# A change to a kernel

A Trainium2 kernel in raw Bass. Each change is traced through the code before it is run; then its result is given, and at the end why.

## The inputs

From the reference program:

~~~python
kernel_name = 'mk_decoder_preln_d1_seqx_r8_5eba38'
~~~

The reference program's inputs, by name, type and shape:

~~~text
x: float32 [2, 256, 512]
ctx_4096: float32 [2, 512, 512]
L0_attn_norm_w: float32 [512]
L0_attn_in_proj_w: float32 [18560, 512]
L0_attn_conv_w: float32 [10240, 4]
L0_attn_conv_b: float32 [10240]
L0_attn_dt_bias: float32 [128]
L0_attn_A_log: float32 [128]
L0_attn_Dp: float32 [128]
L0_attn_gnorm_w: float32 [8192]
L0_attn_out_proj_w: float32 [512, 8192]
L0_xattn_x1_scale: float32 [1]
L0_xattn_x1_zp: float32 [1]
L0_xattn_x2_scale: float32 [1]
L0_xattn_x2_zp: float32 [1]
L0_ffn_W: float32 [512, 512]
L0_ffn_b: float32 [512]
L0_ffn_A: float32 [512, 32]
L0_ffn_Bmat: float32 [32, 512]
L0_ffn_LiMEs: float32 [8, 32]
~~~

## The kernel

This version passes the check below. Parts that the changes do not touch are left out, as marked.

~~~python
import concourse.bass as bass
from concourse import mybir
from contextlib import ExitStack
D = 512
B, S = 2, 256
T = B * S
P = 128
TT = T // P
KT = D // P
HEADS, HD, GROUPS = 128, 64, 8
INNER = HEADS * HD
PAIRS = INNER // P
PPG = PAIRS // GROUPS
TAPS = 4
W_IN = 2 * KT * P
W_ALL = W_IN + D
N_PAR = 8
BC_W = 2 * KT * P
BC_ROW = BC_W + 2 * (TAPS + 1)
CTX = 512
EXPERTS, RANK = 8, 32
GATE = RANK + EXPERTS
MJ = S + P
EPS, EPS_RMS, EPS_G = 1e-5, 1e-5, 1e-5
CENTRE = 128.0
ROUND = 1.5 * 2.0 ** 23
OUT_SCALE = 16.0 / RANK
WARM_UP = 40
EARLY = 92
FILL = 10
NEVER = -3.0e38
def late(count):
    return not isinstance(count, int) or count > 0
def build(nc, x_d, ctx_d, wdt_d, dtpar_d, normw_d, wmain_d, wpar_d, wbc_d, quant_d, wffn_d, ffnb_d,
          gate_d, bmat_d, limes_d, limest_d, out_d):
    f32, f32r, bf16 = mybir.dt.float32, mybir.dt.float32r, mybir.dt.bfloat16
    ALU, ACT, AX = mybir.AluOpType, mybir.ActivationFunctionType, mybir.AxisListType
    ds = bass.ds
    with ExitStack() as ctx:
        def sb(name, shape, dt=f32):
            return ctx.enter_context(nc.sbuf_tensor(name, shape, dt))
        def sem(name):
            return ctx.enter_context(nc.semaphore(name))
        cs_dram = nc.dram_tensor("cs_rows", [HEADS, T], f32).ap()
        acc = sb("acc", [P, TT, D])
# ... lines 46 to 83 left out
        stats = sb("stats", [P, TT, 6])
        mv = sb("mv", [P, TT, 2])
        qpar = sb("qpar", [P, 4])
        qinv = sb("qinv", [P, 2])
# ... lines 88 to 93 left out
        bmat_sb = sb("bmat_sb", [RANK, D])
        minus = sb("minus", [2, P], f32r)
        ctx_first = sb("ctx_first", [P, D], bf16)
        wffn_hi = sb("wffn_hi", [P, 2 * D], f32r)
        wffn_lo = sb("wffn_lo", [P, 2 * D], f32r)
        gate_raw = sb("gate_raw", [P, KT, GATE])
        lnv = sb("lnv", [P, 2, TT])
        lnr = sb("lnr", [P, 2, TT])
        shiftq = sb("shiftq", [P, TT])
        biasb = sb("biasb", [P, D])
        limes = sb("limes", [EXPERTS, RANK])
        limesT = sb("limesT", [RANK, EXPERTS])
        ffn_small = sb("ffn_small", [P, 9, B, EXPERTS])
        ffn_one = sb("ffn_one", [P, 8, TT])
        normed = decay[:].rearrange("p r b h m -> p (r b h m)")[:, 0:TT * D].rearrange("p (t d) -> p t d", t=TT)
        rows = csx[:].rearrange("p r b h m -> p (r b h m)").rearrange("p (n t) -> p n t", t=T)
        wdt = rows[:, 0, :]
        wdt_hi, wdt_lo = y_hi[:, 0, :], y_lo[:, 0, :]
        dtT, csT = rows[:, 3, :], rows[:, 4, :]
        size, onep, rest, above, onesT = rows[:, 1, :], rows[:, 2, :], rows[:, 5, :], sqacc[:], v[:]
        qscaled, ctxsum = rows[:, 0:TT, :], rows[:, TT:TT + B, :]
        qT = hidT[:].rearrange("p r t -> p (r t)").bitcast(bf16).rearrange("p (t d) -> p t d", t=TT)
        identb = sb("identb", [P, P], bf16)
# ... lines 117 to 128 left out
        def ctxq(n):
            return ctx_raw[:, n - 1, :].bitcast(bf16)[:, 0:D] if n else ctx_first[:]
        def wffn(k, lower):
            if k < 2:
                return (wbc_lo if lower else wbc_hi)[:, k * D:(k + 1) * D]
            return (wffn_lo if lower else wffn_hi)[:, (k - 2) * D:(k - 1) * D]
        ps_out = ctx.enter_context(nc.psum_tensor("ps_out", [P, TT, D], f32))
        ps_h = ctx.enter_context(nc.psum_tensor("ps_h", [P, T], f32))
        ps_z = ctx.enter_context(nc.psum_tensor("ps_z", [P, T], f32))
        ps_y = ctx.enter_context(nc.psum_tensor("ps_y", [P, T], f32))
        ps_t = ctx.enter_context(nc.psum_tensor("ps_t", [P, T], f32))
        work = (ps_h, ps_z, ps_y, ps_t)
        expo, logs = ps_out[:, 2, :], ps_out[:, 3, :]
        x_in = [sem(f"x_in{t}") for t in range(TT)]
# ... lines 143 to 159 left out
        pool_sq, pool_rstd = sem("pool_sq"), sem("pool_rstd")
        act_ctx, dve_ctx, dve_half = sem("act_ctx"), sem("dve_ctx"), sem("dve_half")
        c_mm, c_sum, r_sum, out_tile = sem("c_mm"), sem("c_sum"), sem("r_sum"), sem("out_tile")
        bst_done, bstlo_done = sem("bst_done"), sem("bstlo_done")
        ffn_split, ffn_low = sem("ffn_split"), sem("ffn_low")
        ln_step, ln_var, ln_root, ln_out = sem("ln_step"), sem("ln_var"), sem("ln_root"), sem("ln_out")
        q_shift, q_scaled, q_whole = sem("q_shift"), sem("q_scaled"), sem("q_whole")
        c_low, c_two, c_minus = sem("c_low"), sem("c_two"), sem("c_minus")
        dve_sq, ln_last, n_full, n_lo_pool = sem("dve_sq"), sem("ln_last"), sem("n_full"), sem("n_lo_pool")
        q_tr, q_copy = sem("q_tr"), sem("q_copy")
        x_mm, x_add, n_tr, n_hi, n_lo = sem("x_mm"), sem("x_add"), sem("n_tr"), sem("n_hi"), sem("n_lo")
        g_other, z_copy = sem("g_other"), sem("z_copy")
        g_mm, g_copy, bias_row = sem("g_mm"), sem("g_copy"), sem("bias_row")
        mix_dve, mix_act, mix_pe = sem("mix_dve"), sem("mix_act"), sem("mix_pe")
        d_mm, y_done, h_turned = sem("d_mm"), sem("y_done"), sem("h_turned")
        def slots(eng, slot):
            for k in range(PPG):
                slot(eng, k, 0, k, True, False)
            with eng.Fori(1, GROUPS - 1) as g:
                for k in range(PPG):
                    slot(eng, PPG * g + k, g, k, False, False)
            for k in range(PPG):
                slot(eng, PPG * (GROUPS - 1) + k, GROUPS - 1, k, False, True)
        block = ctx.enter_context(nc.Block())
        @block.sync
        def _(eng):
            for t in range(0, TT, 2):
                eng.dma_start(acc[:, t, :], x_d[t // 2, (t % 2) * P:(t % 2 + 1) * P, :]).then_inc(x_in[t], 16)
            eng.dma_start(wdt, wdt_d).then_inc(wdt_in, 16)
            eng.dma_start(normw[:], normw_d).then_inc(pre_in, 16)
# ... lines 190 to 232 left out
            for t in range(TT):
                eng.wait_ge(y_done, t + 1)
                eng.dma_start(out_d[t // 2, (t % 2) * P:(t % 2 + 1) * P, :], acc[:, t, :]).then_inc(stored, 16)
            eng.wait_ge(stored, 16 * TT)
        @block.gpsimd
        def _(eng):
# ... lines 239 to 242 left out
            eng.wait_ge(pre_dve, DVE_VAR)
            eng.tensor_tensor(lnr[:, 0, :], lnv[:, 0, :], half_neg[:], ALU.pow).then_inc(pre_pool, 1)
            eng.tensor_tensor(rstd[:], ms[:], half_neg[:], ALU.pow).then_inc(pre_pool, 1)
            def split_in(r4, r2):
                eng.tensor_scalar(win_hi[:, r2, :], w_raw[:, r4, 0:W_IN], 1.0, 0.0, ALU.mult,
                                  ALU.add).then_inc(hi_win, 1)
            def split_out(r4):
                eng.tensor_scalar(wout_hi[:, r4, :], w_raw[:, r4, W_IN:W_ALL], 1.0, 0.0,
                                  ALU.mult, ALU.add).then_inc(pool_wout, 1)
            def lower_in(r4, r2, n):
                eng.wait_ge(hi_win, n)
                eng.tensor_tensor(win_lo[:, r2, :], w_raw[:, r4, 0:W_IN], win_hi[:, r2, :].bitcast(f32),
                                  ALU.subtract).then_inc(low_win, 1)
            def lower_out(r4, n):
                eng.wait_ge(pool_wout, n)
                eng.tensor_tensor(wout_lo[:, r4, :], w_raw[:, r4, W_IN:W_ALL], wout_hi[:, r4, :].bitcast(f32),
                                  ALU.subtract).then_inc(low_wout, 1)
            def lower_bc(n):
                eng.wait_ge(hi_wbc, n)
                eng.tensor_tensor(wbc_lo[:], bc_raw[:, 0:BC_W], wbc_hi[:].bitcast(f32),
                                  ALU.subtract).then_inc(low_wbc, 1)
            eng.wait_ge(w_in[0], 32)
            lower_bc(1)
# ... lines 266 to 276 left out
            def own_sums(s, r2):
                eng.tensor_copy(cs_own[:, r2], cs_tok[:, :, ds(2 * s, 2)]).then_inc(pool_own, 1)
            never = eng.to_reg(NEVER)
            def select(r2):
                blocks = csx[:, r2].rearrange("p b h m -> p (b h) m")
                for to, at in ((0, 0), (S, P)):
                    eng.affine_select(out=blocks[:, :, to:to + P], in_=blocks[:, :, at:at + P],
                                      compare_op=ALU.is_ge, fill=never, base=0, pattern=[[0, 2 * B], [1, P]],
                                      channel_multiplier=-1).then_inc(pool_sel, 1)
# ... lines 286 to 368 left out
            eng.wait_ge(ffn_split, 1)
            eng.tensor_tensor(wffn_lo[:], bc_raw[:, 0:BC_W], wffn_hi[:].bitcast(f32), ALU.subtract).then_inc(ffn_low, 1)
            eng.wait_ge(dve_ms, GROUPS)
            eng.tensor_tensor(rstd[:, 0:1], ms[:, 0:1], half_neg[:, 0:1], ALU.pow).then_inc(pool_rstd, 1)
            eng.tensor_tensor(rstd[:, 1:TT], ms[:, 1:TT], half_neg[:, 1:TT], ALU.pow).then_inc(pool_rstd, 1)
            def root(r, t):
                eng.wait_ge(ln_var, TT * r + t + 1)
                eng.tensor_tensor(lnr[:, r, t:t + 1], lnv[:, r, t:t + 1], half_neg[:, 0:1],
                                  ALU.pow).then_inc(ln_root, 1)
            def norm(t):
                eng.wait_ge(ln_root, TT + t + 1)
                eng.tensor_scalar(normed[:, t, :], acc[:, t, :], mv[:, t, 0:1], lnr[:, 1, t:t + 1],
                                  ALU.subtract, ALU.mult).then_inc(ln_out, 1)
            def n_lower(t):
                eng.wait_ge(n_hi, t + 1)
                eng.tensor_tensor(xT_lo[:, t, :], xT[:, t, :], xT_hi[:, t, :].bitcast(f32),
                                  ALU.subtract).then_inc(n_lo_pool, 1)
            def two_rows(b):
                eng.wait_ge(c_low, b + 1)
                eng.tensor_tensor(row_two[:, b, :], row_low[:, b, :].bitcast(f32), ctxsum[0:2, b, :],
                                  ALU.subtract).then_inc(c_two, 1)
            def whole(t):
                eng.wait_ge(q_scaled, t + 1)
                eng.tensor_scalar(qscaled[:, t, :], qscaled[:, t, :], 255.0, ROUND, ALU.min, ALU.add).then_inc(q_whole, 1)
            two_rows(0)
            root(0, 0)
            two_rows(1)
            root(0, 1)
            whole(0)
            root(0, 2)
            whole(1)
            root(0, 3)
            whole(2)
            whole(3)
            root(1, 0)
            norm(0)
            root(1, 1)
            root(1, 2)
            root(1, 3)
            n_lower(2)
            n_lower(3)
        @block.scalar
        def _(eng):
            for t in range(1, TT, 2):
                eng.dma_start(acc[:, t, :], x_d[t // 2, (t % 2) * P:(t % 2 + 1) * P, :]).then_inc(x_in[t], 16)
            eng.wait_ge(wdt_in, 16)
            eng.activation(wdt_hi, wdt, ACT.Copy).then_inc(pre_act, 1)
            eng.wait_ge(bc_in, 16)
            eng.activation(wbc_hi[:], bc_raw[:, 0:BC_W], ACT.Copy).then_inc(hi_wbc, 1)
            for t in range(1, TT, 2):
                eng.wait_ge(pre_dve, DVE_NMR)
                eng.activation(normed[:, t, :], acc[:, t, :], ACT.Identity, bias=resid[:, 2, t:t + 1],
                               scale=lnr[:, 0, t:t + 1]).then_inc(pre_act, 1)
            eng.wait_ge(w_in[0], 32)
            eng.activation(win_hi[:, 0, :], w_raw[:, 0, 0:W_IN], ACT.Copy).then_inc(hi_win, 1)
# ... lines 424 to 433 left out
            def tap_bc(which, g, bank, out):
                base = BC_W + which * (TAPS + 1)
                eng.wait_ge(pe_bc, 2 * g + which + 1)
                if late(2 * g):
                    eng.wait_ge(act_bc, 2 * g + which)
                eng.activation(out, bank[:], ACT.Identity, bias=bc_raw[:, base + TAPS:base + TAPS + 1],
                               scale=bc_raw[:, base + TAPS - 1:base + TAPS]).then_inc(act_tapbc, 1)
            def silu_bc(which, g, src):
                eng.wait_ge(dve_convbc, 6 * g + 3 * which + 3)
                if late(2 * g):
                    eng.wait_ge(pe_cb, 2 * g)
                eng.activation(bcT[:, which, :], src, ACT.Silu).then_inc(act_bc, 1)
            def tap(s, g, k):
                r4 = k % 4
                eng.wait_ge(pe_hid, s + 1)
                eng.wait_ge(w_in[r4], 32 * (2 * g + k // 4 + 1))
                if late(s):
                    eng.wait_ge(act_hid, s)
                eng.activation(conv[:], ps_h[:], ACT.Identity, bias=par[:, k, 4:5],
                               scale=par[:, k, 3:4]).then_inc(act_tap, 1)
# ... lines 454 to 508 left out
            def decays(s, k):
                r2 = k % 2
                eng.wait_ge(pool_own, s + 1)
                eng.wait_ge(pool_sel, 2 * s + 2)
                if late(s - 1):
                    eng.wait_ge(pe_y, s - 1)
                for b in range(B):
                    for h in range(2):
                        for t, lo, n in ((2 * b, 0, S), (2 * b + 1, S, P)):
                            done = eng.activation(decay[:, r2, b, h, lo:lo + n], csx[:, r2, b, h, lo:lo + n],
                                                  ACT.Exp, bias=cs_own[:, r2, t, h:h + 1])
                done.then_inc(act_exp, 1)
            def hidden(s, k):
                eng.wait_ge(dve_conv, 3 * s + 3)
                if late(s - 1):
                    eng.wait_ge(dve_v, s - 1)
                eng.activation(hidT[:, k % 2, :], conv[:], ACT.Silu).then_inc(act_hid, 1)
            def gates(s, k):
                eng.wait_ge(pe_gate, s + 1)
                if late(s - 1):
                    eng.wait_ge(dve_yg, s - 1)
                eng.activation(gate[:, k % 2, :], ps_z[:], ACT.Silu).then_inc(act_gate, 1)
            def scale_context(n):
                if not late(n):
                    eng.wait_ge(ctx_in, 16)
                    eng.wait_ge(dve_half, 11)
                eng.activation(ctx_raw[:, ds(n, 1), :], ctx_raw[:, ds(n, 1), :], ACT.Identity, bias=qpar[:, 3:4],
                               scale=qinv[:, 1:2]).then_inc(act_ctx, 1)
            def upper_y(s, k):
                q2 = k % 2
                if late(s - 3):
                    eng.wait_ge(pe_out, s - 3)
                eng.activation(y_hi[:, q2, :], yg[:, q2, :], ACT.Copy,
                               scale=par[:, (k - 2) % PPG, 6:7]).then_inc(act_yhi, 1)
            def square(s, g, k, first):
                if not (first and k < 5):
                    gs, ks = (g, max(k - 4, 0)) if k >= 3 else (g - 1, k - 4 + PPG)
                    eng.wait_ge(pool_sq, (PPG - 1) * gs + ks)
                eng.activation(sq[:, 2 if k == 2 else k % 2, :], yg[:, k % 2, :], ACT.Square).then_inc(act_sq, 1)
            def finish_y(s, g, k, first):
                eng.wait_ge(dve_yg, s - 1)
                upper_y(s, k)
                square(s, g, k, first)
# ... lines 552 to 554 left out
            def column_sums(b):
                eng.wait_ge(c_mm, b + 1)
                eng.wait_ge(act_exp, PAIRS)
                eng.activation(ctxsum[0:2, b, :], work[1 + 2 * b][0:2, :], ACT.Identity, bias=qcon[0:2, 3:4],
                               scale=qcon[0:2, 0:1]).then_inc(c_sum, 1)
            def low_row(b):
                eng.wait_ge(c_sum, b + 1)
                eng.wait_ge(pe_gate, PAIRS)
                eng.activation(row_low[:, b, :], ctxsum[0:2, b, :], ACT.Copy, scale=ident[0:2, 1:2]).then_inc(c_low, 1)
            def scaled(t):
                eng.wait_ge(q_shift, t + 1)
                eng.wait_ge(act_exp, PAIRS)
                eng.activation(qscaled[:, t, :], acc[:, t, :], ACT.Relu, bias=shiftq[:, t:t + 1],
                               scale=lnr[:, 0, t:t + 1]).then_inc(q_scaled, 1)
            def q_turned(t):
                eng.wait_ge(q_tr, t + 1)
                eng.wait_ge(dve_v, PAIRS)
                eng.activation(qT[:, t, :], ps_out[:, t, :], ACT.Identity, bias=unround[:]).then_inc(q_copy, 1)
            def row_sums(t):
                eng.wait_ge(x_mm, t + 1)
                eng.activation(rowsum[:, t:t + 1], ps_out[:, t, D // 2:D // 2 + 1], ACT.Copy,
                               scale=qcon[:, 5:6]).then_inc(r_sum, 1)
            def n_copy(t):
                eng.wait_ge(n_tr, t + 1)
                eng.wait_ge(low_wout, PAIRS)
                eng.activation(xT[:, t, :], ps_out[:, t, :], ACT.Copy).then_inc(n_full, 1)
            def n_upper(t):
                eng.wait_ge(n_full, t + 1)
                eng.activation(xT_hi[:, t, :], xT[:, t, :], ACT.Copy).then_inc(n_hi, 1)
            def anchor_copy(t):
                eng.wait_ge(g_mm, t + 1)
                eng.activation(halves[:, t, :, 1], ps_out[0:GATE, t, 0:P // 2], ACT.Copy).then_inc(g_copy, 1)
            def other_copy(t):
                eng.wait_ge(g_other, t + 1)
                eng.activation(halves[0:RANK, t, :, 0], ps_out[0:RANK, t, P // 2:P], ACT.Copy).then_inc(z_copy, 1)
            column_sums(0)
            column_sums(1)
# ... lines 592 to 603 left out
            q_turned(0)
            scaled(2)
            q_turned(1)
            scaled(3)
            q_turned(2)
            row_sums(0)
            row_sums(1)
            q_turned(3)
            row_sums(2)
            row_sums(3)
            n_copy(0)
            n_upper(0)
            anchor_copy(0)
            n_copy(1)
            n_upper(1)
            n_copy(2)
            anchor_copy(1)
            n_copy(3)
            anchor_copy(2)
            anchor_copy(3)
            n_upper(2)
            n_upper(3)
            other_copy(0)
            other_copy(1)
            eng.wait_ge(mix_dve, MIX_LOGITS)
            eng.activation(ffn_small[:, 3], ffn_small[:, 2], ACT.Exp).then_inc(mix_act, 1)
            eng.wait_ge(mix_dve, MIX_THRESH)
            eng.activation(ffn_small[:, 6], ffn_small[:, 5], ACT.Exp, scale=-2.0).then_inc(mix_act, 1)
            other_copy(2)
            other_copy(3)
            eng.wait_ge(mix_pe, 3)
            eng.activation(wT, ps_out[0:EXPERTS, 1, 0:T // 2], ACT.Copy).then_inc(mix_act, 1)
            for b in range(B):
                half = slice(b * S, (b + 1) * S)
                eng.wait_ge(mix_dve, MIX_ZP + b)
                eng.activation(zst[0:RANK, half], zp[:, half], ACT.Copy).then_inc(mix_act, 1)
                eng.activation(zst[RANK:2 * RANK, half], zp[:, half], ACT.Copy).then_inc(mix_act, 1)
        @block.vector
        def _(eng):
            n_pre = [0]
            def pre(ins):
                n_pre[0] += 1
                ins.then_inc(pre_dve, 1)
# ... lines 647 to 650 left out
            for t in range(TT):
                eng.wait_ge(x_in[t], 16)
                pre(eng.bn_stats(stats[:, t, :], acc[:, t, :]))
                eng.wait_ge(pre_dve, n_pre[0])
                pre(eng.bn_aggr(mv[:, t, :], stats[:, t, :]))
            eng.wait_ge(pre_dve, n_pre[0])
            pre(eng.tensor_scalar(lnv[:, 0, :], mv[:, :, 1], 1.0 + EPS_RMS, EPS * EPS_RMS, ALU.mult, ALU.add))
            pre(eng.tensor_scalar(ms[:], mv[:, :, 1], EPS, None, ALU.add))
            assert n_pre[0] == DVE_VAR
            eng.wait_ge(pre_act, 1)
            pre(eng.tensor_tensor(wdt_lo, wdt, wdt_hi.bitcast(f32), ALU.subtract))
            eng.wait_ge(pre_pool, POOL_LNR)
            pre(eng.scalar_tensor_tensor(out=resid[:, 2, :], in0=mv[:, :, 0], scalar=-1.0, in1=lnr[:, 0, :],
                                         op0=ALU.mult, op1=ALU.mult))
            assert n_pre[0] == DVE_NMR
            for t in range(0, TT, 2):
                pre(eng.tensor_scalar(normed[:, t, :], acc[:, t, :], mv[:, t, 0:1], lnr[:, 0, t:t + 1],
                                      ALU.subtract, ALU.mult))
            assert n_pre[0] == DVE_H
            eng.wait_ge(pre_pool, POOL_RSTD)
            pre(eng.tensor_scalar(resid[:, 0, :], rstd[:], 1.0, None, ALU.add))
            pre(eng.scalar_tensor_tensor(out=resid[:, 1, :], in0=mv[:, :, 0], scalar=-1.0, in1=rstd[:],
                                         op0=ALU.mult, op1=ALU.mult))
            assert n_pre[0] == DVE_RES
# ... lines 675 to 686 left out
            def convolve(out, src, w, done, count):
                src_b = src.rearrange("p (b t) -> p b t", b=B)
                out_b = out.rearrange("p (b t) -> p b t", b=B)
                for n, back in enumerate((1, 2, 3)):
                    if n:
                        eng.wait_ge(done, count + n)
                    eng.scalar_tensor_tensor(out=out_b[:, :, back:], in0=src_b[:, :, 0:S - back],
                                             scalar=w[:, TAPS - 1 - back:TAPS - back], in1=out_b[:, :, back:],
                                             op0=ALU.mult, op1=ALU.add).then_inc(done, 1)
            def conv_group(which, g, bank, out):
                base = BC_W + which * (TAPS + 1)
                eng.wait_ge(act_tapbc, 2 * g + which + 1)
                convolve(out, bank[:], bc_raw[:, base:base + TAPS], dve_convbc, 6 * g + 3 * which)
# ... lines 700 to 764 left out
            def mask(s, g, k):
                eng.wait_ge(act_exp, s)
                if k == 1:
                    eng.wait_ge(dve_cb, 2 * g + 2)
                q2 = (k - 1) % 2
                eng.tensor_tensor(decay[:, q2], decay[:, q2], cbm[:].unsqueeze(2).broadcast_to([P, B, 2, MJ]),
                                  ALU.mult).then_inc(dve_m, 1)
            def conv_hidden(s, k):
                eng.wait_ge(act_tap, s + 1)
                convolve(conv[:], ps_h[:], par[:, k, 0:TAPS], dve_conv, 3 * s)
            def constants():
# ... lines 776 to 782 left out
                eng.tensor_tensor(qcon[:, 4:5], qpar[:, 0:1], qpar[:, 0:1], ALU.mult).then_inc(dve_half, 1)
                eng.memset(unround[:], -(ROUND + CENTRE)).then_inc(dve_half, 1)
                eng.memset(onesf[:], 1.0).then_inc(dve_half, 1)
                eng.wait_ge(dve_half, 9)
# ... lines 787 to 790 left out
            def quantise_context(n):
                x = ctx_raw[:, ds(n, 1), :]
                halves = ctx_raw[:].bitcast(bf16)
                eng.wait_ge(act_ctx, n + 1)
                eng.tensor_scalar(x, x, 0.0, 255.0, ALU.max, ALU.min).then_inc(dve_ctx, 1)
                eng.wait_ge(dve_ctx, 2 * n + 1)
                out = halves[:, ds(n - 1, 1), 0:D] if late(n) else ctx_first[:].unsqueeze(1)
                eng.tensor_scalar(out, x, ROUND, -(ROUND + CENTRE), ALU.add, ALU.add).then_inc(dve_ctx, 1)
            def scale_hidden(s, k):
                q2 = (k - 1) % 2
                eng.wait_ge(pe_tr, s)
                if late(s - 2):
                    eng.wait_ge(pe_y, s - 2)
                own = dt_tok[:, :, ds(2 * (s - 1), 2)].unsqueeze(3).broadcast_to([P, TT, 2, HD])
                eng.tensor_tensor(hid_dt[:, q2].rearrange("p t (h c) -> p t h c", h=2),
                                  ps_t[:].rearrange("p (t h c) -> p t h c", t=TT, h=2), own,
                                  ALU.mult).then_inc(dve_hiddt, 1)
            def combine(s, k):
                combine_skip(s, k)
                combine_gate(s, k)
            def combine_skip(s, k):
                eng.wait_ge(pe_y, s - 1)
                eng.wait_ge(act_hid, s - 1)
                if late(s - 2):
                    eng.wait_ge(dve_yg, s - 2)
                eng.scalar_tensor_tensor(out=v[:], in0=hidT[:, k % 2, :], scalar=par[:, (k - 2) % PPG, 5:6],
                                         in1=ps_y[:], op0=ALU.mult, op1=ALU.add).then_inc(dve_v, 1)
            def combine_gate(s, k):
                eng.wait_ge(act_gate, s - 1)
                if late(s - 3):
                    eng.wait_ge(dve_ylo, s - 3)
                eng.wait_ge(dve_v, s - 1)
                eng.tensor_tensor(yg[:, k % 2, :], v[:], gate[:, k % 2, :], ALU.mult).then_inc(dve_yg, 1)
            def lower_y(s, k):
                q2 = k % 2
                eng.wait_ge(act_yhi, s - 1)
                eng.scalar_tensor_tensor(out=y_lo[:, q2, :], in0=yg[:, q2, :],
                                         scalar=par[:, (k - 2) % PPG, 6:7],
                                         in1=y_hi[:, q2, :].bitcast(f32), op0=ALU.mult,
                                         op1=ALU.subtract).then_inc(dve_ylo, 1)
            def mean_squares(g):
                eng.wait_ge(pe_ss, g + 1)
                eng.tensor_scalar(ms[:], ps_t[:, 0:TT], 1.0 / (INNER // GROUPS), EPS_G, ALU.mult,
                                  ALU.add).then_inc(dve_ms, 1)
            def add_group(g):
                eng.wait_ge(pool_rstd, g + 1)
                eng.wait_ge(pe_out, PPG * (g + 1))
                for t in range(TT):
                    add_tile(t)
            def add_tile(t):
                eng.scalar_tensor_tensor(out=acc[:, t, :], in0=ps_out[:, t, :], scalar=rstd[:, t:t + 1],
                                         in1=acc[:, t, :], op0=ALU.mult, op1=ALU.add).then_inc(dve_acc, 1)
            slots(eng, slot)
            mask(PAIRS, GROUPS, 0)
# ... lines 845 to 857 left out
            eng.scalar_tensor_tensor(out=y_last_lo, in0=yg[:, 1, :], scalar=par[:, PPG - 1, 6:7],
                                     in1=y_last_hi.bitcast(f32), op0=ALU.mult, op1=ALU.subtract).then_inc(dve_ylo, 1)
            def last_group(t):
                eng.wait_ge(out_tile, t + 1)
                eng.wait_ge(pool_rstd, GROUPS + min(t, 1))
                add_tile(t)
                eng.wait_ge(dve_acc, TT * (GROUPS - 1) + t + 1)
            def moments(r, t):
                eng.bn_stats(stats[:, t, :], acc[:, t, :]).then_inc(ln_step, 1)
            def spread(r, t):
                eng.wait_ge(ln_step, 2 * (TT * r + t) + 1)
                eng.bn_aggr(mv[:, t, :], stats[:, t, :]).then_inc(ln_step, 1)
                eng.wait_ge(ln_step, 2 * (TT * r + t) + 2)
                eng.tensor_scalar(lnv[:, r, t:t + 1], mv[:, t, 1:2], EPS, None if r else qcon[:, 4:5], ALU.add,
                                  *(() if r else (ALU.mult,))).then_inc(ln_var, 1)
            def offset(t):
                eng.wait_ge(ln_root, t + 1)
                eng.scalar_tensor_tensor(out=shiftq[:, t:t + 1], in0=mv[:, t, 0:1], scalar=lnr[:, 0, t:t + 1],
                                         in1=qpar[:, 1:2], op0=ALU.mult, op1=ALU.subtract,
                                         reverse1=True).then_inc(q_shift, 1)
            def cross(t):
                eng.wait_ge(x_mm, t + 1)
                eng.scalar_tensor_tensor(out=acc[:, t, :], in0=work[t][:], scalar=qcon[:, 2:3],
                                         in1=acc[:, t, :], op0=ALU.mult, op1=ALU.add).then_inc(x_add, 1)
            def second(t):
                eng.wait_ge(x_add, t + 1)
                moments(1, t)
                spread(1, t)
            def norm(t):
                eng.wait_ge(ln_root, TT + t + 1)
                eng.tensor_scalar(normed[:, t, :], acc[:, t, :], mv[:, t, 0:1], lnr[:, 1, t:t + 1],
                                  ALU.subtract, ALU.mult).then_inc(ln_last, 1)
            def n_lower(t):
                eng.wait_ge(n_hi, t + 1)
                eng.tensor_tensor(xT_lo[:, t, :], xT[:, t, :], xT_hi[:, t, :].bitcast(f32),
                                  ALU.subtract).then_inc(n_lo, 1)
            last_group(0)
            moments(0, 0)
            spread(0, 0)
            last_group(1)
            moments(0, 1)
            offset(0)
            spread(0, 1)
            last_group(2)
            moments(0, 2)
            offset(1)
            spread(0, 2)
            last_group(3)
            moments(0, 3)
            offset(2)
            spread(0, 3)
            cross(0)
            offset(3)
            second(0)
            cross(1)
            second(1)
            cross(2)
            second(2)
            norm(1)
            cross(3)
            second(3)
            norm(2)
            norm(3)
            n_lower(0)
            n_lower(1)
            eng.wait_ge(out_tile, TT)
            eng.tensor_scalar(zst[stack_end, :], ones[stack_end, 0:1].broadcast_to([2, T]), -1.0, None,
                              ALU.mult).then_inc(bias_row, 1)
            eng.wait_ge(bst_done, 3)
            eng.scalar_tensor_tensor(out=bst[stack_end, :], in0=bst[stack_end, :].bitcast(f32),
                                     scalar=ident[stack_end, 3 * RANK + 1:3 * RANK + 2], in1=biasb[stack_end, :],
                                     op0=ALU.mult, op1=ALU.subtract).then_inc(bias_row, 1)
            n_mix = [0]
            def mix(ins):
                n_mix[0] += 1
                ins.then_inc(mix_dve, 1)
            def settle():
                eng.wait_ge(mix_dve, n_mix[0])
# ... lines 936 to 985 left out
            eng.wait_ge(bst_done, 1)
            eng.tensor_tensor(bst[RANK:2 * RANK, :], bmat, bst[0:RANK, :].bitcast(f32), ALU.subtract).then_inc(bstlo_done, 1)
            eng.wait_ge(mix_pe, 4)
            eng.wait_ge(z_copy, TT)
            for b in range(B):
                half = slice(b * S, (b + 1) * S)
# ... lines 992 to 1007 left out
        def _(eng):
            mm = nc.tensor.matmul
            def tr(out, src, n=P):
                return nc.tensor.transpose(out, src, ident[:n, :n])
            def keep_up(bank, n):
                for _ in range(n):
                    mm(bank[:, 0:P], identb[:], identb[:], start=True, stop=True)
# ... lines 1015 to 1027 left out
            def project(out, w_hi, w_lo, done):
                n = 0
                for w, h in ((w_hi, hT_hi), (w_hi, hT_lo), (w_lo, hT_hi)):
                    for k in range(KT):
                        last = mm(out, w[:, k * P:(k + 1) * P], h[:, k, :], start=n == 0, stop=n == 3 * KT - 1)
                        n += 1
                last.then_inc(done, 1)
# ... lines 1035 to 1045 left out
            def start_up():
                project(ps_y[:], wbc_hi[:, KT * P:], wbc_lo[:, KT * P:], pe_bc)
                eng.wait_ge(pre_dve, DVE_CS)
                for n, src in enumerate((dtT, csT)):
                    for t in range(TT):
                        last = tr(ps_out[:, n, t * P:(t + 1) * P], src[:, t * P:(t + 1) * P])
                    last.then_inc(pre_pe, 1)
# ... lines 1053 to 1091 left out
            def turn(s, r2):
                eng.wait_ge(act_hid, s + 1)
                for t in range(TT):
                    done = tr(ps_t[:, t * P:(t + 1) * P], hidT[:, r2, t * P:(t + 1) * P])
                done.then_inc(pe_tr, 1)
# ... lines 1097 to 1118 left out
            def products_of_bc(g, upper, lower):
                eng.wait_ge(act_bc, 2 * g + 2)
                for b, bank in ((1, upper), (0, lower)):
                    q = b * S
                    mm(bank[:, 0:S], bcT[:, 0, q:q + P], bcT[:, 1, q:q + S], start=True, stop=True)
                    mm(bank[:, S:MJ], bcT[:, 0, q + P:q + S], bcT[:, 1, q + P:q + S], start=True,
                       stop=True).then_inc(pe_cb, 1)
# ... lines 1126 to 1138 left out
            def project_out(s, g, k, tiles=range(TT)):
                pair, q2, q4 = (k - 3) % PPG, (k - 3) % 2, (k - 3) % 4
                eng.wait_ge(dve_ylo, s - 2)
                for t in tiles:
                    if k == 3 and late(TT * g):
                        eng.wait_ge(dve_acc, TT * (g - 1) + t + 1)
                    for n, (y, w) in enumerate(((y_hi, wout_hi), (y_hi, wout_lo), (y_lo, wout_hi))):
                        done = mm(ps_out[:, t, :], y[:, q2, t * P:(t + 1) * P], w[:, q4, :],
                                  start=pair == 0 and n == 0, stop=pair == PPG - 1 and n == 2)
                if tiles[-1] == TT - 1:
                    done.then_inc(pe_out, 1)
            def sum_channels(s, g):
                eng.wait_ge(pool_sq, (PPG - 1) * (g + 1))
                eng.wait_ge(dve_hiddt, s)
                for t in range(TT):
                    done = mm(ps_t[:, t:t + 1], sqacc[:, t * P:(t + 1) * P], ones[:], start=True, stop=True)
                done.then_inc(pe_ss, 1)
            slots(eng, slot)
            def column_products(b):
                for k in range(KT):
                    done = mm(work[1 + 2 * b][:], onesb[:], ctxq(b * KT + k), start=k == 0, stop=k == KT - 1)
                done.then_inc(c_mm, 1)
            def column_of_squares(n, src):
                for t in range(TT):
                    done = mm(ps_h[:, n * TT + t:n * TT + t + 1], src[:, t * P:(t + 1) * P], ones[:], start=True, stop=True)
                return done
            def last_two(t):
                last4 = (PAIRS - 1) % 4
                eng.wait_ge(act_yhi, PAIRS)
                mm(ps_out[:, t, :], y_last_hi[:, t * P:(t + 1) * P], wout_hi[:, last4, :], start=False, stop=False)
                mm(ps_out[:, t, :], y_last_hi[:, t * P:(t + 1) * P], wout_lo[:, last4, :], start=False, stop=False)
                eng.wait_ge(dve_ylo, PAIRS)
                mm(ps_out[:, t, :], y_last_lo[:, t * P:(t + 1) * P], wout_hi[:, last4, :], start=False,
                   stop=True).then_inc(out_tile, 1)
# ... lines 1173 to 1196 left out
            def products(out, lower, upper, t, passes=(0, 1, 2)):
                for n in passes:
                    x, part = ((xT_hi, upper), (xT_hi, lower), (xT_lo, upper))[n]
                    for k in range(KT):
                        mm(out, x[:, t, k * P:(k + 1) * P], part(k), start=n == 0 and k == 0,
                           stop=n == 2 and k == KT - 1)
            def turn_rounded(t):
                eng.wait_ge(q_whole, t + 1)
                eng.wait_ge(dve_acc, TT * (GROUPS - 1) + t + 1)
                for k in range(KT):
                    done = tr(ps_out[:, t, k * P:(k + 1) * P], qscaled[:, t, k * P:(k + 1) * P])
                done.then_inc(q_tr, 1)
            def cross(t):
                eng.wait_ge(q_copy, t + 1)
                for k in range(KT):
                    turned = qT[:, t, k * P:(k + 1) * P]
                    mm(work[t][:], turned, ctxq(t // 2 * KT + k), start=False, stop=k == KT - 1)
                    done = mm(ps_out[:, t, D // 2:D // 2 + 1], turned, onesb[:, 0:1], start=k == 0, stop=k == KT - 1)
                done.then_inc(x_mm, 1)
            def context_row(t):
                b = t // 2
                eng.wait_ge(c_minus, 1)
                eng.wait_ge(c_two, b + 1)
                mm(work[t][:], minus[:], row_two[:, b, :], start=True, stop=False)
            def turn_normed(t):
                if t == 0:
                    eng.wait_ge(ln_out, 1)
                else:
                    eng.wait_ge(ln_last, t)
                eng.wait_ge(r_sum, t + 1)
                for k in range(KT):
                    done = tr(ps_out[:, t, k * P:(k + 1) * P], normed[:, t, k * P:(k + 1) * P])
                done.then_inc(n_tr, 1)
            def anchor_columns(t):
                eng.wait_ge(n_full, t + 1)
                for k in range(KT):
                    done = mm(ps_out[0:GATE, t, 0:P // 2], gate_raw[:, k, :], xT[:, t, k * P + 1:(k + 1) * P:2],
                              start=k == 0, stop=k == KT - 1)
                done.then_inc(g_mm, 1)
            def other_columns(t):
                eng.wait_ge(g_copy, TT)
                for k in range(KT):
                    done = mm(ps_out[0:RANK, t, P // 2:P], gate_raw[:, k, 0:RANK], xT[:, t, k * P:(k + 1) * P:2],
                              start=k == 0, stop=k == KT - 1)
                done.then_inc(g_other, 1)
            def ffn(t, passes=(0, 1, 2)):
                eng.wait_ge(x_add, t + 1)
                eng.wait_ge(ffn_low, 1)
                eng.wait_ge(low_wbc, GROUPS + 1)
                eng.wait_ge(n_hi, t + 1)
                if passes[-1] == 2:
                    if t < 2:
                        eng.wait_ge(n_lo, t + 1)
                    else:
                        eng.wait_ge(n_lo_pool, t - 1)
                products(work[t][:], lambda k: wffn(k, True), lambda k: wffn(k, False), t, passes)
            eng.wait_ge(dve_half, 12)
            eng.wait_ge(c_sum, 2)
            eng.wait_ge(dve_v, PAIRS)
            keep_up(work[3], FILL)
            turn_rounded(0)
            context_row(0)
            context_row(1)
            keep_up(work[3], FILL)
            cross(0)
            turn_rounded(1)
            context_row(2)
            keep_up(work[3], FILL // 2)
            cross(1)
            turn_rounded(2)
            context_row(3)
            turn_rounded(3)
            cross(2)
            cross(3)
            turn_normed(0)
            keep_up(work[0], FILL)
            eng.wait_ge(ffn_in, 64)
            anchor_columns(0)
            turn_normed(1)
            ffn(0, (0,))
            anchor_columns(1)
            turn_normed(2)
            turn_normed(3)
            anchor_columns(2)
            anchor_columns(3)
            ffn(0, (1,))
            eng.wait_ge(g_copy, TT)
            anchors = zh[:].rearrange("r (b a two) -> r b a two", b=B, two=2)[:, :, :, 1]
            for b in range(B):
                done = nc.tensor.transpose(ps_out[:, 2, b * EXPERTS:(b + 1) * EXPERTS], anchors[RANK:GATE, b, :],
                                           ident[RANK:GATE, RANK:GATE])
            done.then_inc(h_turned, 1)
            for b in range(B):
                done = mm(ps_out[:, 3, b * EXPERTS:(b + 1) * EXPERTS], anchors[0:RANK, b, :], limesT[:],
                          start=True, stop=True)
            done.then_inc(mix_pe, 1)
            other_columns(0)
            eng.wait_ge(mix_dve, MIX_ABS)
            for n in range(2):
                done = mm(ps_out[:, 3, (2 + n) * P:(3 + n) * P], ffn_one[:, 0, n:n + 1].broadcast_to([P, P]), ident[:],
                          start=True, stop=True)
            done.then_inc(mix_pe, 1)
            other_columns(1)
            ffn(0, (2,))
            ffn(1)
            eng.wait_ge(mix_dve, MIX_LOGITS)
            other_columns(2)
            other_columns(3)
            ffn(2, (0, 1))
            eng.wait_ge(mix_dve, MIX_WT)
            for b in range(B):
                done = tr(ps_out[0:EXPERTS, 1, b * P:(b + 1) * P], ffn_small[:, 7, b, :])
            done.then_inc(mix_pe, 1)
            ffn(2, (2,))
            eng.wait_ge(mix_act, 3)
            mm(ps_out[0:RANK, 0, 0:T // 2], limes[:], wT, start=True, stop=True).then_inc(mix_pe, 1)
            def adapt(t):
                eng.wait_ge(mix_dve, MIX_ZP + 2 + t // 2)
                eng.wait_ge(mix_act, 5 + 2 * (t // 2))
                mm(work[t][:], zst[:, t * P:(t + 1) * P], bst, start=False, stop=True,
                   skip_group_check=True).then_inc(d_mm, 1)
            ffn(3, (0, 1))
            eng.wait_ge(bstlo_done, 1)
            eng.wait_ge(bst_done, 2)
            eng.wait_ge(bias_row, 2)
            adapt(0)
            adapt(1)
            ffn(3, (2,))
            adapt(2)
            adapt(3)
DVE_VAR = 4 + 2 * TT + 2
DVE_NMR = DVE_VAR + 2
DVE_H = DVE_NMR + TT // 2
DVE_RES = DVE_H + 2
DVE_HT = DVE_RES + KT
DVE_ONEP = DVE_HT + 2
DVE_CS = DVE_ONEP + 4 + B
ACT_HT = 1 + TT // 2
ACT_SIZE = ACT_HT + KT + 2
ACT_TOK = ACT_SIZE + 4
POOL_LNR = 3
POOL_RSTD = POOL_LNR + 1
PE_DT = KT + 1
PE_TOK = PE_DT + 2
MIX_ABS = 3
MIX_LOGITS = MIX_ABS + 3 + 2
MIX_THRESH = MIX_LOGITS + 3 + B + 1
MIX_WT = MIX_THRESH + 7
MIX_ZP = MIX_WT + 1
# ... lines 1346 to 1348 left out
    def by_width(w):
        return w.T.reshape(KT, P, -1).transpose(1, 0, 2)
# ... lines 1351 to 1390 left out
def kernel(**inputs):
# ... lines 1392 to 1397 left out
    for name, a in lay_out(inputs).items():
        a = np.ascontiguousarray(a)
        arrays[f"in_{name}"] = a
        args.append(nc.dram_tensor(f"in_{name}", a.shape, mb.dt.from_np(a.dtype), kind="ExternalInput").ap())
    args.append(nc.dram_tensor("out_x", (B, S, D), mb.dt.float32, kind="ExternalOutput").ap())
# ... lines 1403 to 1406 left out
~~~

## The check

Each version is built for the chip and then run in the instruction-level simulator with its race detector on. The run must end, and the outputs must be finite and agree with the reference within bounds. A version can fail by a data race, a semaphore race, a deadlock, NaN or inf, wrong values, a read of memory that it has not written, or a refusal by the build. The simulator fills memory that was never written with NaN and refuses most reads of bytes that still belong to an earlier tile.

## Change 1, to the kernel above

~~~diff
--- before.py
+++ after.py
@@ -100,6 +100,7 @@
         lnv = sb("lnv", [P, 2, TT])
         lnr = sb("lnr", [P, 2, TT])
         shiftq = sb("shiftq", [P, TT])
+        shiftn = sb("shiftn", [P, TT])
         biasb = sb("biasb", [P, D])
         limes = sb("limes", [EXPERTS, RANK])
         limesT = sb("limesT", [RANK, EXPERTS])
@@ -166,6 +167,7 @@
         q_shift, q_scaled, q_whole = sem("q_shift"), sem("q_scaled"), sem("q_whole")
         c_low, c_two, c_minus = sem("c_low"), sem("c_two"), sem("c_minus")
         dve_sq, ln_last, n_full, n_lo_pool = sem("dve_sq"), sem("ln_last"), sem("n_full"), sem("n_lo_pool")
+        ln_shift = sem("ln_shift")
         q_tr, q_copy = sem("q_tr"), sem("q_copy")
         x_mm, x_add, n_tr, n_hi, n_lo = sem("x_mm"), sem("x_add"), sem("n_tr"), sem("n_hi"), sem("n_lo")
         g_other, z_copy = sem("g_other"), sem("z_copy")
@@ -376,9 +378,9 @@
                 eng.tensor_tensor(lnr[:, r, t:t + 1], lnv[:, r, t:t + 1], half_neg[:, 0:1],
                                   ALU.pow).then_inc(ln_root, 1)
             def norm(t):
-                eng.wait_ge(ln_root, TT + t + 1)
-                eng.tensor_scalar(normed[:, t, :], acc[:, t, :], mv[:, t, 0:1], lnr[:, 1, t:t + 1],
-                                  ALU.subtract, ALU.mult).then_inc(ln_out, 1)
+                eng.wait_ge(ln_shift, t + 1)
+                eng.tensor_scalar(normed[:, t, :], acc[:, t, :], lnr[:, 1, t:t + 1], shiftn[:, t:t + 1],
+                                  ALU.mult, ALU.add).then_inc(ln_out, 1)
             def n_lower(t):
                 eng.wait_ge(n_hi, t + 1)
                 eng.tensor_tensor(xT_lo[:, t, :], xT[:, t, :], xT_hi[:, t, :].bitcast(f32),
@@ -387,24 +389,15 @@
                 eng.wait_ge(c_low, b + 1)
                 eng.tensor_tensor(row_two[:, b, :], row_low[:, b, :].bitcast(f32), ctxsum[0:2, b, :],
                                   ALU.subtract).then_inc(c_two, 1)
-            def whole(t):
-                eng.wait_ge(q_scaled, t + 1)
-                eng.tensor_scalar(qscaled[:, t, :], qscaled[:, t, :], 255.0, ROUND, ALU.min, ALU.add).then_inc(q_whole, 1)
             two_rows(0)
             root(0, 0)
             two_rows(1)
-            root(0, 1)
-            whole(0)
-            root(0, 2)
-            whole(1)
-            root(0, 3)
-            whole(2)
-            whole(3)
-            root(1, 0)
-            norm(0)
-            root(1, 1)
-            root(1, 2)
-            root(1, 3)
+            for t in range(1, TT):
+                root(0, t)
+            for t in range(TT - 1):
+                root(1, t)
+                norm(t)
+            root(1, TT - 1)
             n_lower(2)
             n_lower(3)
         @block.scalar
@@ -610,27 +603,25 @@
             row_sums(1)
             q_turned(3)
             row_sums(2)
-            row_sums(3)
             n_copy(0)
             n_upper(0)
+            row_sums(3)
             anchor_copy(0)
             n_copy(1)
             n_upper(1)
+            anchor_copy(1)
             n_copy(2)
-            anchor_copy(1)
+            n_upper(2)
             n_copy(3)
             anchor_copy(2)
             anchor_copy(3)
-            n_upper(2)
             n_upper(3)
-            other_copy(0)
-            other_copy(1)
             eng.wait_ge(mix_dve, MIX_LOGITS)
             eng.activation(ffn_small[:, 3], ffn_small[:, 2], ACT.Exp).then_inc(mix_act, 1)
             eng.wait_ge(mix_dve, MIX_THRESH)
             eng.activation(ffn_small[:, 6], ffn_small[:, 5], ACT.Exp, scale=-2.0).then_inc(mix_act, 1)
-            other_copy(2)
-            other_copy(3)
+            for t in range(TT):
+                other_copy(t)
             eng.wait_ge(mix_pe, 3)
             eng.activation(wT, ps_out[0:EXPERTS, 1, 0:T // 2], ACT.Copy).then_inc(mix_act, 1)
             for b in range(B):
@@ -883,6 +874,13 @@
                 eng.wait_ge(x_add, t + 1)
                 moments(1, t)
                 spread(1, t)
+            def whole(t):
+                eng.wait_ge(q_scaled, t + 1)
+                eng.tensor_scalar(qscaled[:, t, :], qscaled[:, t, :], 255.0, ROUND, ALU.min, ALU.add).then_inc(q_whole, 1)
+            def norm_offset(t):
+                eng.wait_ge(ln_root, TT + t + 1)
+                eng.scalar_tensor_tensor(out=shiftn[:, t:t + 1], in0=mv[:, t, 0:1], scalar=-1.0,
+                                         in1=lnr[:, 1, t:t + 1], op0=ALU.mult, op1=ALU.mult).then_inc(ln_shift, 1)
             def norm(t):
                 eng.wait_ge(ln_root, TT + t + 1)
                 eng.tensor_scalar(normed[:, t, :], acc[:, t, :], mv[:, t, 0:1], lnr[:, 1, t:t + 1],
@@ -899,24 +897,29 @@
             offset(0)
             spread(0, 1)
             last_group(2)
+            whole(0)
             moments(0, 2)
             offset(1)
             spread(0, 2)
             last_group(3)
+            whole(1)
             moments(0, 3)
             offset(2)
             spread(0, 3)
             cross(0)
+            whole(2)
             offset(3)
             second(0)
             cross(1)
+            whole(3)
+            norm_offset(0)
             second(1)
             cross(2)
+            norm_offset(1)
             second(2)
-            norm(1)
             cross(3)
+            norm_offset(2)
             second(3)
-            norm(2)
             norm(3)
             n_lower(0)
             n_lower(1)
@@ -1219,10 +1222,10 @@
                 eng.wait_ge(c_two, b + 1)
                 mm(work[t][:], minus[:], row_two[:, b, :], start=True, stop=False)
             def turn_normed(t):
-                if t == 0:
-                    eng.wait_ge(ln_out, 1)
+                if t < TT - 1:
+                    eng.wait_ge(ln_out, t + 1)
                 else:
-                    eng.wait_ge(ln_last, t)
+                    eng.wait_ge(ln_last, 1)
                 eng.wait_ge(r_sum, t + 1)
                 for k in range(KT):
                     done = tr(ps_out[:, t, k * P:(k + 1) * P], normed[:, t, k * P:(k + 1) * P])
@@ -1265,21 +1268,21 @@
             cross(1)
             turn_rounded(2)
             context_row(3)
+            cross(2)
             turn_rounded(3)
-            cross(2)
+            turn_normed(0)
             cross(3)
-            turn_normed(0)
-            keep_up(work[0], FILL)
             eng.wait_ge(ffn_in, 64)
             anchor_columns(0)
             turn_normed(1)
             ffn(0, (0,))
             anchor_columns(1)
             turn_normed(2)
+            ffn(0, (1,))
             turn_normed(3)
             anchor_columns(2)
             anchor_columns(3)
-            ffn(0, (1,))
+            ffn(1, (0,))
             eng.wait_ge(g_copy, TT)
             anchors = zh[:].rearrange("r (b a two) -> r b a two", b=B, two=2)[:, :, :, 1]
             for b in range(B):
@@ -1290,24 +1293,22 @@
                 done = mm(ps_out[:, 3, b * EXPERTS:(b + 1) * EXPERTS], anchors[0:RANK, b, :], limesT[:],
                           start=True, stop=True)
             done.then_inc(mix_pe, 1)
-            other_columns(0)
+            ffn(0, (2,))
             eng.wait_ge(mix_dve, MIX_ABS)
             for n in range(2):
                 done = mm(ps_out[:, 3, (2 + n) * P:(3 + n) * P], ffn_one[:, 0, n:n + 1].broadcast_to([P, P]), ident[:],
                           start=True, stop=True)
             done.then_inc(mix_pe, 1)
-            other_columns(1)
-            ffn(0, (2,))
-            ffn(1)
+            ffn(1, (1, 2))
             eng.wait_ge(mix_dve, MIX_LOGITS)
-            other_columns(2)
-            other_columns(3)
-            ffn(2, (0, 1))
+            for t in range(TT):
+                other_columns(t)
+            ffn(2, (0,))
             eng.wait_ge(mix_dve, MIX_WT)
             for b in range(B):
                 done = tr(ps_out[0:EXPERTS, 1, b * P:(b + 1) * P], ffn_small[:, 7, b, :])
             done.then_inc(mix_pe, 1)
-            ffn(2, (2,))
+            ffn(2, (1, 2))
             eng.wait_ge(mix_act, 3)
             mm(ps_out[0:RANK, 0, 0:T // 2], limes[:], wT, start=True, stop=True).then_inc(mix_pe, 1)
             def adapt(t):
~~~

### Trace

**1. The hunks, in order.**
- SBUF: new `shiftn` [P, TT], 16 bytes a partition.
- Semaphore: new `ln_shift`.
- Pool `norm(t)`: waits `ln_shift`, reads `acc`, `lnr[:, 1]`, `shiftn`, and writes `normed[:, t]`, now for t = 0, 1, 2.
- Pool: `whole` is gone; the roots are in loops.
- Scalar: `row_sums(3)` after `n_copy(0)` and `n_upper(0)`; `anchor_copy(1)` and `n_upper(2)` earlier; all four `other_copy` after the second Exp.
- Vector: `whole` (on `qscaled`) and `norm_offset` (`mv`, `lnr`, `shiftn`) added; `norm` only for t = 3.
- PE `turn_normed`: `ln_out` t + 1 for t < 3, `ln_last` 1 for t = 3.
- PE: `turn_normed(0)` before `cross(3)`; a `keep_up` into `work[0]` removed; `ffn` passes respaced; all `other_columns` after `MIX_LOGITS`.

**2. The normalisation.** Is `shiftn` written before it is read, and is the value right? `norm_offset(t)` waits `ln_root` TT+t+1 and writes (mean × -1) × rstd into `shiftn[:, t]`. Pool waits `ln_shift` t+1, then computes acc·rstd + shiftn, which equals (acc − mean)·rstd. `mv[:, t]` is complete, since `spread` waits `ln_step` 2*(TT*r+t)+2 before its last instruction. `acc[:, t]` is complete, since `second` waits `x_add` t+1. All operands lie in SBUF, which Pool may use. `ln_shift` and `ln_root` each have one incrementing engine, in tile order. Closed by `eng.wait_ge(ln_shift, t + 1)`.

**3. Do Pool and Vector wait on each other?** Pool runs root(1,0), norm(0), root(1,1), norm(1), root(1,2), norm(2), root(1,3).
- t = 0: `second(0)` raises `ln_var` to 5, root(1,0) makes `ln_root` 5, `norm_offset(0)` makes `ln_shift` 1, and norm(0) runs.
- t = 1: `second(1)` gives `ln_var` 6, root(1,1) `ln_root` 6, then `norm_offset(1)`, issued after `cross(2)`, gives `ln_shift` 2.
- t = 3: `norm_offset(2)` precedes `second(3)`, so norm(2) and root(1,3) can follow; `ln_root` 8 frees Vector's `norm(3)`.

No cycle here.

**4. `whole` on Vector.** `whole(0)` needs `q_scaled` 1, which needs `q_shift` 1; `offset(0)` stands before it. `whole(1)` follows `offset(1)`. `cross(0)` on Vector needs `x_mm` 1, hence `q_whole` 1, already issued. `whole(2)` follows `offset(2)`; Scalar reaches `scaled(2)` after `q_turned(0)`, whose `q_tr` 1 is available. `cross(1)` needs `q_whole` 2, issued. `whole(3)` follows `offset(3)`; `cross(2)` needs `q_whole` 3, and PE's `turn_rounded(3)` needs 4, issued before `cross(3)` on Vector. Closed for order; `q_scaled` and `q_whole` order the bytes.

**5. PE and Scalar around `turn_normed(0)`.** It needs `ln_out` 1 and `r_sum` 1. Scalar does `row_sums(0)` after `q_turned(2)`, whose `q_tr` 3 is issued earlier. `cross(3)` then needs `q_copy` 4; Scalar reaches `q_turned(3)` after `row_sums(1)`, with `x_mm` 2 met. `n_copy(0)` needs `n_tr` 1, given before `cross(3)`; `row_sums(3)` needs `x_mm` 4 and comes later. No hang.

`n_copy(0)` and `n_upper(0)` now may write `xT` and `xT_hi` while PE still runs `cross(3)`, which reads `qT` and the context. Where `xT` and `xT_hi` lie is left out, so nothing is concluded from it.

**6. The later turns.** `anchor_columns(1)` needs `n_full` 2, and Scalar's `n_copy(1)` stands after `anchor_copy(0)`, whose `g_mm` 1 is already issued. `anchor_columns(2)` needs `n_full` 3, behind `anchor_copy(1)`, whose `g_mm` 2 is issued. `turn_normed(3)` waits `ln_last` 1 and `r_sum` 4. Each bank of `ps_out` is rewritten only after `r_sum` or `n_full`.

**7. The respaced `ffn` passes.** Does interleaving break a sum? `ffn(0)` accumulates in `work[0]` and `ffn(1)` in `work[1]`, separate banks. Pass 0 alone has `start`; the Trainium skill's PSUM page says that such a matmul clears bits only in its own bank. Pass 2 of t = 0 and 1 waits `n_lo`. The removed `keep_up` fed nothing, because pass 0 starts anew. This closes.

**8. The moved `other_copy`: is bank 1 still released before PE reuses it?** PE issues `other_columns(1)` into `ps_out[0:RANK, 1, P // 2:P]`, columns 64 to 127, partitions 0 to 31, raising `g_other` to 2. Scalar reads the same bytes in `other_copy(1)` and raises `z_copy`. PE then does `ffn(2, (0,))`, `eng.wait_ge(mix_dve, MIX_WT)` and `tr(ps_out[0:EXPERTS, 1, b * P:(b + 1) * P], ...)`. For b = 0 that writes columns 0 to 127, partitions 0 to 7: the same bank, quadrant and partly the same bytes.

Before the change, Scalar issued `other_copy(1)` ahead of both Exps. The second Exp feeds the Vector work between `MIX_THRESH` and `MIX_WT`. Scalar's queue is strict FIFO, so `MIX_WT` came behind that copy.

Now the second Exp precedes `other_copy(0)`. Vector can reach `MIX_WT` (`MIX_THRESH` + 7) from that Exp alone, while Scalar is still in its copies.

**9. Does another wait close it?** `ffn(2, (0,))` waits `x_add` 3, `ffn_low`, `low_wbc` and `n_hi` 3; `n_upper(2)` is issued before the Exps, so it says nothing. `eng.wait_ge(g_copy, TT)` concerns the anchor copies. PE's `mix_act` 3, which does follow the copies through `wT`, stands after the transposes. The printed Vector wait `eng.wait_ge(z_copy, TT)` stands after `mix_pe` 4, later still. Part of the Vector mixing is left out; no printed line adds a `z_copy` wait before `MIX_WT`.

Nothing therefore orders Scalar's read in `other_copy(1)` with PE's transpose. The PSUM page of the Trainium skill states that a TensorE write and a ScalarE read on one bank and quadrant at once are a collision.

**10. The other banks.** Bank 0 is reused by the `limes` matmul after `mix_act` 3, and that increment is behind every `other_copy`. Banks 2 and 3 get no later write after `other_columns`, and their mixing results were consumed before `MIX_LOGITS`, as far as the printed order shows.

**11. Weighing.** The printed semaphores form no cycle, and the arithmetic of the norm is unchanged in meaning. The fault is bank 1: the transposes of the mixing weights may overwrite columns that Scalar's `other_copy(1)` has yet to read. The order is missing on every schedule, so a race detector should report it before any value is compared. The forecast is a data race in PSUM.

Verdict before the run: it fails with a data race (chance of passing: 7 in 100).

### Result

The version failed with a data race.

~~~text
PsumBankConflict: PSUM bank conflict (core 0): PE WRITE(ps_out) and the earlier Activation READ(ps_out) both use PSUM bank 1, partitions 0-31, and nothing orders them: the earlier instruction is Activation instruction #924 and engine PE is only synchronized with Activation instructions through #922.
Prior Instruction I-1944 : ACT Activation wait:S[g_other]>=2 out=[dt.float32@v_set+128:[[512, 32], [2, 64]]] in=[dt.float32@ps_out_set+576:[[2048, 32], [1, 64]], 0, 1, 0] func=ActivationFunctionType.Copy  update:S[z_copy]++1
Current Instruction I-4913 :  PE Matmult wait:S[mix_dve]>=21 out=[dt.float32@ps_out_set+512:[[2048, 8], [1, 128]]] in=[dt.float32@ident_set:[[128, 128], [1, 128]], dt.float32@ffn_small_set+112:[[144, 128], [1, 8]]] start_tensor_calc=True stop_tensor_calc=True is_transpose=True tile_size=(128, 32) tile_position=(0, 0) 
~~~

## Trying a fix

Step 8 found this fault. I-1944 (#924) is `other_copy(1)`, reading columns 64 to 127 of bank 1. I-4913 is the first transpose, b = 0, after `MIX_WT` = 21. Its synchronization ends at #922, two Scalar instructions too early. `z_copy` 2 supplies the missing order.

~~~diff
--- before.py
+++ after.py
@@ -1306,4 +1306,5 @@
             ffn(2, (0,))
             eng.wait_ge(mix_dve, MIX_WT)
+            eng.wait_ge(z_copy, 2)
             for b in range(B):
                 done = tr(ps_out[0:EXPERTS, 1, b * P:(b + 1) * P], ffn_small[:, 7, b, :])
~~~

Scalar raises `z_copy` to 2 when `other_copy(1)` completes, so both transposes follow its read. That copy needs `g_other` 2, raised before the new wait, and the second Exp, which `MIX_WT` likely needs already, so no cycle appears. Increments 3 and 4 follow the counted ones. Bank 0 keeps `mix_act` 3. What remains is a second fault hidden behind the first, in left-out aliases or mixing lines; a pass is much likelier. Chance of passing: 88 in 100.

The patched version passed the check.

The run confirms that PE's wait for `z_copy` 2 supplies the missing order and that nothing else in the patched version fails the check; the patched version was not run on a chip. This cures the fault. Count 2 covers the bank 1 copy and leaves `other_copy(2)` and `other_copy(3)` free to overlap the transposes. The forecast's "likely needs already" rested on left-out Vector lines, and the message bears it out: PE is synchronized through #922, the second Exp, two Scalar instructions before `other_copy(1)`.

## Why change 1 failed

The deciding rule is in the message and on the Trainium skill's PSUM page: a TensorE write and a ScalarE read of one bank and quadrant must be ordered. In the passing kernel `other_copy(1)` stood before both Exps, so `MIX_WT`, which by the message reaches the second Exp, covered it. A run on a chip could go wrong: `PSUM_COLLISION` and wrong reads when they meet, or columns overwritten before the copy reads them (not run).

The trace in hindsight. The forecast was right, by the right cause; steps 8 and 9 decided it.

Step 6 is false in "Each bank of `ps_out` is rewritten only after `r_sum` or `n_full`": `cross` writes its column of `ps_out` after `q_copy`, before `r_sum`; `other_columns` waits `g_copy`, and the weight transposes wait `mix_dve` 21, the very spot that failed.

Step 9 rested partly on left-out Vector lines, as it said; the result settles that no hidden wait covers the copy. Step 5's open place of `xT` is settled for the simulator only, by the patched version's pass.

To carry over. When a change moves a PSUM access later on its engine's queue, recheck every later access by another engine to that bank and quadrant: a wait that covered the moved access only through a following instruction, here the second Exp, may no longer cover it.
